# A change to a kernel

A Trainium2 kernel in Tile. Each change is traced through the code before it is run; then its result is given, and at the end why.

## The inputs

From the reference program:

~~~python
kernel_name = 'mk_cond_seq_d1_seqx_r2_a9e13e'
_drawn_inputs = setup_inputs
def setup_inputs(seed: int=0):
    np.random.seed(seed)
    _w = jnp.asarray
    def _rec_inputs():
        import jax
        import jax.numpy as jnp
        _rk = jax.random.key(seed)
        x = 7.22e-05 + 1 * jax.random.normal(jax.random.fold_in(_rk, 1), (2, 2048, 512), jnp.float32)
        _lenS = 2048 - jax.random.randint(jax.random.fold_in(_rk, 7), (2,), 0, max(1, 2048 // 4) + 1, jnp.int32)
        _lenS2 = 2048 - jax.random.randint(jax.random.fold_in(_rk, 8), (2,), 0, max(1, 2048 // 4) + 1, jnp.int32)
        cond_1024 = 0.0061147 + 1.02565 * jax.random.normal(jax.random.fold_in(_rk, 11), (2, 512), jnp.float32)
        return (x, cond_1024)
    x, cond_1024 = _rec_inputs()
    def _L0_cond_setup():
        import jax, jax.numpy as jnp
        import numpy as np
        DIM = 512
        FF_MULT = 2
        EPS = 1e-06
        def _ln(x):
            mu = jnp.mean(x, axis=-1, keepdims=True)
            var = jnp.mean(jnp.square(x - mu), axis=-1, keepdims=True)
            return (x - mu) * jax.lax.rsqrt(var + EPS)
        key = jax.random.key(seed)
        ks = jax.random.split(key, 12)
        b, n, d = (4, 1024, DIM)
        h = FF_MULT * d
        s = lambda fan_in: 1.0 / np.sqrt(fan_in)
        return {'x': jax.random.normal(ks[0], (b, n, d), jnp.float32), 't': jax.random.normal(ks[1], (b, d), jnp.float32), 'ada_w': jax.random.normal(ks[2], (d, 6 * d), jnp.float32) * s(d), 'ada_b': jnp.zeros((6 * d,), jnp.float32), 'ssm_w1': jax.random.normal(ks[3], (d, d), jnp.float32) * s(d), 'ssm_b1': jnp.zeros((d,), jnp.float32), 'ssm_w2': jax.random.normal(ks[4], (d, d), jnp.float32) * s(d), 'ssm_b2': jnp.zeros((d,), jnp.float32), 'ff_w1': jax.random.normal(ks[5], (d, h), jnp.float32) * s(d), 'ff_b1': jnp.zeros((h,), jnp.float32), 'ff_w2': jax.random.normal(ks[6], (h, d), jnp.float32) * s(h), 'ff_b2': jnp.zeros((d,), jnp.float32)}
    _L0_cond_all = _L0_cond_setup()
    _L0_cond_in = {k: v for k, v in _L0_cond_all.items() if k in ('ada_w', 'ada_b', 'ssm_w1', 'ssm_b1', 'ssm_w2', 'ssm_b2', 'ff_w1', 'ff_b1', 'ff_w2', 'ff_b2')}
    del _L0_cond_all
    return {'x': x, 'cond_1024': cond_1024, 'L0_cond_ada_w': _L0_cond_in['ada_w'], 'L0_cond_ada_b': _L0_cond_in['ada_b'], 'L0_cond_ssm_w1': _L0_cond_in['ssm_w1'], 'L0_cond_ssm_b1': _L0_cond_in['ssm_b1'], 'L0_cond_ssm_w2': _L0_cond_in['ssm_w2'], 'L0_cond_ssm_b2': _L0_cond_in['ssm_b2'], 'L0_cond_ff_w1': _L0_cond_in['ff_w1'], 'L0_cond_ff_b1': _L0_cond_in['ff_b1'], 'L0_cond_ff_w2': _L0_cond_in['ff_w2'], 'L0_cond_ff_b2': _L0_cond_in['ff_b2']}
def setup_inputs(seed=0):
    import zlib
    import numpy as np
    out = dict(_drawn_inputs(seed))
    spreads = {'L0_cond_ada_b': (0.0, 0.1),
     'L0_cond_ssm_b1': (0.0, 0.1),
     'L0_cond_ssm_b2': (0.0, 0.1),
     'L0_cond_ff_b1': (0.0, 0.1),
     'L0_cond_ff_b2': (0.0, 0.1)}
    factors = {}
    for name, (base, spread) in spreads.items():
        noise = np.random.default_rng([zlib.crc32(name.encode()), seed]).standard_normal(out[name].shape)
        drawn = base * np.exp(spread * noise) if base else spread * noise
        out[name] = jnp.asarray(drawn.astype(out[name].dtype))
    for name, factor in factors.items():
        out[name] = (out[name] * factor).astype(out[name].dtype)
    return out
~~~

## The kernel

This version passes the check below.

~~~python
from contextlib import ExitStack
import concourse.bass as bass
import concourse.tile as tile
from concourse import bass_isa, mybir
from concourse._compat import with_exitstack
from concourse.masks import make_identity
F32 = mybir.dt.float32
F32R = mybir.dt.float32r
AF = mybir.ActivationFunctionType
ALU = mybir.AluOpType
EPS = 1e-06
class InOrder:
    def __init__(self, tc, engine):
        self.tc, self.engine = tc, engine
    def __getattr__(self, name):
        make = getattr(self.engine, name)
        def issue(*args, **kwargs):
            ins = make(*args, **kwargs)
            if hasattr(ins, "ins"):
                self.tc.keep_in_program_order(ins)
            return ins
        return issue
def run(*jobs):
    jobs = list(jobs)
    while jobs:
        jobs = [job for job in jobs if next(job, job) is not job]
@with_exitstack
def kernel_body(
    ctx: ExitStack,
    tc: tile.TileContext,
    x: bass.AP,
    cond: bass.AP,
    ada_w: bass.AP,
    ada_b: bass.AP,
    w1: bass.AP,
    b1: bass.AP,
    w2: bass.AP,
    b2: bass.AP,
    fw1: bass.AP,
    fb1: bass.AP,
    fw2: bass.AP,
    fb2: bass.AP,
    out: bass.AP,
):
    nc = tc.nc
    pe, act, dve, pool, sp = (
        InOrder(tc, e) for e in (nc.tensor, nc.scalar, nc.vector, nc.gpsimd, nc.sync)
    )
    P = 128
    B, N, D = x.shape
    H = fw1.shape[1]
    KD = D // P
    KH = H // P
    C = 4
    TB = C * P
    NBLK = B * N // TB
    PER_B = N // TB
    NADA = ada_w.shape[1] // D
    const = ctx.enter_context(tc.tile_pool(name="const", bufs=1))
    dram = ctx.enter_context(tc.tile_pool(name="dram", bufs=1, space=bass.MemoryType.DRAM))
    gp = ctx.enter_context(tc.tile_pool(name="gate", bufs=1))
    big = ctx.enter_context(tc.tile_pool(name="big", bufs=5))
    work = ctx.enter_context(tc.tile_pool(name="work", bufs=1))
    small = ctx.enter_context(tc.tile_pool(name="small", bufs=2))
    stage_ctx = ctx.enter_context(ExitStack())
    stage = stage_ctx.enter_context(tc.tile_pool(name="stage", bufs=4))
    ps_h = ctx.enter_context(tc.tile_pool(name="ps_h", bufs=4, space=bass.MemoryType.PSUM))
    ps_o = ctx.enter_context(tc.tile_pool(name="ps_o", bufs=4, space=bass.MemoryType.PSUM))
    x_blk = x.flatten_outer_dims().rearrange("(i p c) d -> i p c d", p=P, c=C)
    out_blk = out.flatten_outer_dims().rearrange("(i p c) d -> i p c d", p=P, c=C)
    def big_tile(name):
        return big.tile([P, C, D], F32, tag="big", name=name)
    def stage_tile(name):
        return stage.tile([P, C, D], F32, tag="stage", name=name)
    def half_tile(name):
        return work.tile([P, D], F32, tag="xn", name=name, bufs=XN)
    def res_tile(name):
        return work.tile([P, D], F32, tag="res", name=name, bufs=2)
    XN, NN, NH = 3, 6, 3
    WARM = (6, 6, 16, 3)
    ident = const.tile([P, P], F32, tag="ident", name="ident")
    make_identity(nc, ident)
    mhalf = const.tile([P, C], F32, tag="mhalf", name="mhalf")
    pool.memset(mhalf, -0.5)
    one = const.tile([P, 1], F32, tag="one", name="one")
    pool.memset(one, 1.0)
    R_ADA = 0
    R_B1 = R_ADA + NADA * KD
    R_FB1 = R_B1 + KD
    ROWS = R_FB1 + KH
    crow = half_tile("crow")[: B * KD, :P]
    rows = half_tile("rows")[:R_B1, :P]
    brows = half_tile("brows")[: ROWS - R_B1, :P]
    sp.dma_start(out=crow, in_=cond.rearrange("b (k p) -> (b k) p", p=P))
    xs = {}
    def load_x(i, pieces=1):
        xs[i] = big_tile(f"x_{i}")
        n = C // pieces
        for c in range(0, C, n):
            sp.dma_start(out=xs[i][:, c : c + n, :], in_=x_blk[i][:, c : c + n, :])
    ada_k = ada_w.rearrange("(k p) n -> p k n", p=P)
    ada = {}
    def load_ada(g, t):
        ada[g] = t
        sp.dma_start(out=t, in_=ada_k[:, :, g * D : (g + 1) * D])
    def ada_tile(name):
        return work.tile([P, C, D], F32, tag="ada", name=name)
    def parts_of(name, w, where=const):
        shape = [P, w.shape[0] // P, w.shape[1]]
        return (
            where.tile(shape, F32R, tag=f"{name}_hi", name=f"{name}_hi"),
            where.tile(shape, F32R, tag=f"{name}_lo", name=f"{name}_lo"),
        )
    def split_w(t, both, r, n, engine=pool):
        hi, lo = (part[:, r, n] for part in both)
        act.activation(hi, t, AF.Copy)
        engine.tensor_tensor(lo, t, hi.bitcast(F32), ALU.subtract)
    def load_w(name, w, r, n, new, pieces=1):
        src = w.rearrange("(k p) n -> p k n", p=P)
        t = new(f"{name}_{r}_{n}")
        m = KD // pieces
        for k in range(0, KD, m):
            sp.dma_start(
                out=t[:, k : k + m, :], in_=src[:, r + k : r + k + m, n : n + D]
            )
        return [
            lambda k=k: split_w(t[:, k, :], parts[name], r + k, slice(n, n + D)) for k in range(KD)
        ]
    parts = {name: parts_of(name, w) for name, w in (("w1", w1), ("w2", w2), ("fw1", fw1))}
    first = [stage_tile("ada_a"), stage_tile("ada_b")]
    w1_t = stage_tile("w1_t")
    w1_k = w1.rearrange("(k p) n -> p k n", p=P)
    chunk = {}
    for kk in range(KD):
        chunk[kk] = first[kk // 2].rearrange("p c (h z) -> p (c h) z", z=P)
        chunk[kk] = chunk[kk][:, kk % 2 * 2 * KD : (kk % 2 + 1) * 2 * KD, :].rearrange(
            "p (g k) z -> p g k z", g=2
        )
        for g in range(2):
            n = g * D + kk * P
            sp.dma_start(out=chunk[kk][:, g], in_=ada_k[:, :, n : n + P])
        if kk == 0:
            sp.dma_start(out=rows, in_=ada_b.rearrange("(k p) -> k p", p=P))
            load_x(0, C)
        sp.dma_start(out=w1_t[:, kk, :], in_=w1_k[:, kk, :])
    sp.dma_start(out=brows[:KD, :], in_=b1.rearrange("(k p) -> k p", p=P))
    sp.dma_start(out=brows[KD:, :], in_=fb1.rearrange("(k p) -> k p", p=P))
    split_w2 = load_w("w2", w2, 0, 0, stage_tile, 2)
    load_x(1)
    load_ada(2, ada_tile("ada_2_0"))
    siluT = const.tile([P, KD, B], F32, tag="siluT", name="siluT")
    pt = ps_o.tile([P, 512], F32, tag="o", name="condT")
    pe.transpose(pt[:, : B * KD], crow, ident[: B * KD, : B * KD])
    act.activation(
        siluT.rearrange("p k b -> p b k"),
        pt[:, : B * KD].rearrange("p (b k) -> p b k", b=B),
        AF.Silu,
    )
    table = small.tile([P, 1], F32, tag="table", name="table", bufs=1)
    act.activation(table, one, AF.Gelu)
    warm = ps_h.tile([P, 512], F32, tag="h", name="warm")
    def warm_up(n):
        for _ in range(n):
            pe.matmul(warm[:, :P], ident, ident, start=True, stop=True)
    colsT = const.tile([P, ROWS], F32, tag="colsT", name="colsT")
    b1T = colsT[:, R_B1:R_FB1]
    fb1T = colsT[:, R_FB1:ROWS]
    adabT = colsT[:, R_ADA:R_B1].rearrange("p (g k) -> p g k", k=KD)
    def columns(t, r):
        pt = ps_o.tile([P, 512], F32, tag="o", name=f"rowsT_{r}")
        n = t.shape[0]
        pe.transpose(pt[:, :n], t, ident[:n, :n])
        act.copy(colsT[:, r : r + n], pt[:, :n])
    mods = {
        which: const.tile([P, 2, KD, B], F32, tag=f"mod{which}", name=f"mod{which}")
        for which in (1, 2)
    }
    gate, kept = {}, {}
    def partial(acc, src, b):
        for k in range(KD):
            if k == 0:
                dve.tensor_scalar(acc, src(k), siluT[:, k, b : b + 1], None, ALU.mult)
            else:
                dve.scalar_tensor_tensor(
                    acc, src(k), siluT[:, k, b : b + 1], acc, ALU.mult, ALU.add
                )
            yield
    def sums(name, acc, n, banks=ps_o, tag="o"):
        pm = banks.tile([P, 512], F32, tag=tag, name=f"pm_{name}")
        for j in range(n):
            pe.matmul(
                pm[:, j : j + 1], acc[:, j * P : (j + 1) * P], one, start=True, stop=True
            )
        return pm
    def first_modulation(kk):
        acc = res_tile(f"acc_{kk}")[:, : 2 * P]
        job = partial(
            acc.rearrange("p (g z) -> p g z", g=2), lambda k: chunk[kk][:, :, k, :], 0
        )
        def rest():
            pm = sums(f"mod1_{kk}", acc, 2)
            for g in range(2):
                act.activation(
                    mods[1][:, g, kk, 0:1],
                    pm[:, g : g + 1],
                    AF.Identity,
                    bias=adabT[:, g, kk : kk + 1],
                )
        return job, rest
    def ada_partial(g, b):
        acc = work.tile([P, D], F32, tag="acc", name=f"acc_{g}_{b}", bufs=1)
        return acc, partial(acc, lambda k: ada[g][:, k, :], b)
    def second_modulation(g):
        acc, job = ada_partial(g, 0)
        def rest():
            pm = sums(f"mod2_{g}", acc, KD, ps_h, "h")
            dve.tensor_tensor(mods[2][:, g - 3, :, 0], pm[:, :KD], adabT[:, g, :], ALU.add)
        return job, rest
    def add_all(out, acc):
        pool.partition_all_reduce(out, acc, P, bass_isa.ReduceOp.add)
    def new_gate(which, b):
        return gp.tile([P, 2, D], F32, tag=f"gate{which}", name=f"gate{which}_{b}")
    def make_gate(which, g, b, acc, t, n):
        add_all(t[:, 0, :], acc)
        row, row2 = half_tile(f"adab_{g}_{b}")[:n], half_tile(f"bias_{g}_{b}")[:n]
        sp.dma_start(
            out=row, in_=ada_b[g * D : (g + 1) * D].unsqueeze(0).to_broadcast([n, D])
        )
        sp.dma_start(out=row2, in_=(b2, fb2)[which - 1].unsqueeze(0).to_broadcast([n, D]))
        def rest():
            dve.tensor_tensor(t[:n, 0, :], t[:n, 0, :], row, ALU.add)
            dve.tensor_tensor(t[:n, 1, :], t[:n, 0, :], row2, ALU.mult)
        return rest
    def first_gate(which, g):
        gate[which] = new_gate(which, 0)
        acc, job = ada_partial(g, 0)
        return job, lambda: make_gate(which, g, 0, acc, gate[which], P)
    def later(b):
        for g in range(NADA):
            load_ada(g, ada_tile(f"ada_{g}_{b}"))
            yield
            acc, job = ada_partial(g, b)
            run(job)
            which = 1 + g // 3
            if g % 3 == 2:
                t = ada[g][:, :2, :]
                rest = make_gate(which, g, b, acc, t, 1)
                yield
                rest()
                kept[which, b] = dram.tile([1, 2, D], F32, tag=f"g{g}_{b}", name=f"g{g}_{b}")
                sp.dma_start(out=kept[which, b], in_=t[:1])
            else:
                row = half_tile(f"mrow_{g}_{b}")
                add_all(row, acc)
                yield
                row = row.rearrange("p (k z) -> p k z", z=P)
                diag = res_tile(f"diag_{g}_{b}").rearrange("p (k z) -> p k z", z=P)
                eye = ident.unsqueeze(1).to_broadcast([P, KD, P])
                dve.tensor_tensor(diag, row, eye, ALU.mult)
                col = small.tile([P, KD], F32, tag="mcol", name=f"mcol_{g}_{b}")
                dve.tensor_reduce(col, diag, mybir.AxisListType.X, ALU.add)
                dve.tensor_tensor(
                    mods[which][:, g % 3, :, b], col, adabT[:, g, :], ALU.add
                )
    def load_gate(which, b):
        gate[which] = new_gate(which, b)
        sp.dma_start(out=gate[which], in_=kept[which, b].to_broadcast([P, 2, D]))
    stat, raw, transit = {}, {}, {}
    def stats(i, which, pieces=1):
        xt = xs[i]
        st = small.tile([P, C, nc.vector.BN_STATS_DIM], F32, tag="st", name=f"st{which}_{i}")
        mv = small.tile([P, C, nc.vector.BN_AGGR_DIM], F32, tag="mv", name=f"mv{which}_{i}")
        ve = small.tile([P, C], F32, tag="ve", name=f"ve{which}_{i}")
        rstd = small.tile([P, C], F32, tag="rstd", name=f"rstd{which}_{i}")
        stat[i, which] = mv, rstd
        n = C // pieces
        for c in range(C + 1):
            if c < C:
                dve.bn_stats(st[:, c, :], xt[:, c, :])
                yield
            if c:
                dve.bn_aggr(mv[:, c - 1, :], st[:, c - 1, :])
                yield
                if c % n == 0:
                    s = slice(c - n, c)
                    dve.tensor_scalar(ve[:, s], mv[:, s, 1], EPS, None, ALU.add)
                    pool.tensor_tensor(rstd[:, s], ve[:, s], mhalf[:, s], ALU.pow)
                    yield
    def norm(i, which, c, t):
        mv, rstd = stat[i, which]
        dve.tensor_scalar(
            t, xs[i][:, c, :], mv[:, c, 0:1], rstd[:, c : c + 1], ALU.subtract, ALU.mult
        )
    def transposed(i, which):
        t = big_tile(f"T{which}_{i}").rearrange("p j z -> p (j z)")
        tv = t.rearrange("p (j c k t) -> p c k j t", j=4, c=C, k=KD)
        for c in range(C):
            xn = half_tile(f"xn{which}_{i}_{c}")
            norm(i, which, c, xn)
            dve.transpose(tv[:, c], xn.rearrange("p (k j t) -> p k j t", j=4, t=32))
            if c == C // 2 - 1:
                yield
        d = dram.tile([4, P, TB], F32, tag="T", name=f"D{which}_{i}", bufs=2)
        sp.dma_start(
            out=d.rearrange("j p z -> p j z"), in_=t.rearrange("p (j z) -> p j z", j=4)
        )
        transit[i, which] = d
    def arrived(i, which):
        d = transit.pop((i, which))
        r = big_tile(f"raw{which}_{i}")
        for j in range(4):
            sp.dma_start(
                out=r[32 * j : 32 * (j + 1)], in_=d[j].rearrange("(q f) z -> f q z", f=32)
            )
        r = r.rearrange("p q (c k t) -> p k c q t", c=C, k=KD)
        raw[i, which] = [r[:, k] for k in range(KD)]
    def add_bias(i, which):
        for c in range(C):
            pool.tensor_tensor(xs[i][:, c, :], xs[i][:, c, :], gate[which][:, 1, :], ALU.add)
    def split(name, tag, bufs, shape, make):
        f = work.tile([P, TB], F32, tag="f", name=f"f_{name}", bufs=2)
        hi = work.tile([P, TB], F32R, tag=f"{tag}hi", name=f"hi_{name}", bufs=bufs)
        lo = work.tile([P, TB], F32R, tag=f"{tag}lo", name=f"lo_{name}", bufs=bufs)
        make(shape(hi))
        make(shape(f))
        dve.tensor_tensor(lo, f, hi.bitcast(F32), ALU.subtract)
        return hi, lo
    ns = {}
    def modulated(i, which, k):
        b = i // PER_B
        src = raw[i, which][k]
        flat = len(src.shape) == 2
        shift, scale = (mods[which][:, s, k, b : b + 1] for s in range(2))
        ns[i, which, k] = split(
            f"n{which}_{i}_{k}",
            "n",
            NN,
            lambda o: o if flat else o.rearrange("p (c q t) -> p c q t", c=C, q=4),
            lambda o: act.activation(o, src, AF.Identity, bias=shift, scale=scale),
        )
    W = {1: ("w1", "w2", b1T, AF.Gelu), 2: ("fw1", "fw2", fb1T, AF.Gelu_apprx_tanh)}
    hs, phs, pos = {}, {}, {}
    def hidden(i, which, m, k, passes=(0, 1)):
        whi, wlo = parts[W[which][0]]
        if k == 0 and 0 in passes:
            phs[m] = ps_h.tile([P, TB], F32, tag="h", name=f"ph{which}_{i}_{m}")
        ph, cols = phs[m], slice(m * P, (m + 1) * P)
        nhi, nlo = ns[i, which, k]
        if 0 in passes:
            pe.matmul(ph, whi[:, k, cols], nhi, start=(k == 0), stop=False)
            pe.matmul(ph, wlo[:, k, cols], nhi, start=False, stop=False)
        if 1 in passes:
            pe.matmul(ph, whi[:, k, cols], nlo, start=False, stop=(k == KD - 1))
    def gelu(i, which, m):
        _, _, bT, func = W[which]
        ph = phs.pop(m)
        hs[i, which, m] = split(
            f"h{which}_{i}_{m}",
            "h",
            NH,
            lambda o: o,
            lambda o: act.activation(o, ph, func, bias=bT[:, m : m + 1]),
        )
    def units(which):
        return KD if which == 1 else KH
    def second(i, which, m, slots=range(C)):
        whi, wlo = parts[W[which][1]]
        last = m == units(which) - 1
        hhi, hlo = hs[i, which, m]
        for c in slots:
            if m == 0:
                pos[i, which, c] = ps_o.tile([P, D], F32, tag="o", name=f"po{which}_{i}_{c}")
            po, cols = pos[i, which, c], slice(c * P, (c + 1) * P)
            pe.matmul(po, hhi[:, cols], whi[:, m, :], start=(m == 0), stop=False)
            pe.matmul(po, hhi[:, cols], wlo[:, m, :], start=False, stop=False)
        for c in slots:
            po, cols = pos[i, which, c], slice(c * P, (c + 1) * P)
            pe.matmul(po, hlo[:, cols], whi[:, m, :], start=False, stop=last)
    def residual(i, which):
        ts = {}
        for c in range(C + 1):
            if c < C:
                ts[c] = res_tile(f"res{which}_{i}_{c}")
                dve.tensor_tensor(ts[c], pos.pop((i, which, c)), gate[which][:, 0, :], ALU.mult)
                yield
            if c:
                c = c - 1
                dve.tensor_tensor(xs[i][:, c, :], xs[i][:, c, :], ts[c], ALU.add)
                if which == 2 and c % 2:
                    s = slice(c - 1, c + 1)
                    sp.dma_start(out=out_blk[i][:, s, :], in_=xs[i][:, s, :])
                yield
    def transposed_pe(i, which, banks, tag):
        xn = big_tile(f"xn{which}_{i}")
        def norms():
            for c in range(C):
                norm(i, which, c, xn[:, c, :])
                yield
        def tile_of(k):
            pt = banks.tile([P, TB], F32, tag=tag, name=f"pt{which}_{i}_{k}")
            for c in range(C):
                pe.transpose(
                    pt[:, c * P : (c + 1) * P], xn[:, c, k * P : (k + 1) * P], ident
                )
            raw.setdefault((i, which), {})[k] = pt
        return norms(), tile_of
    job, rest = first_modulation(0)
    next(job)
    next(job)
    warm_up(WARM[0])
    columns(rows, R_ADA)
    run(job, stats(0, 1, 2))
    for g in (1, 4):
        dve.tensor_scalar(adabT[:, g, :], adabT[:, g, :], 1.0, None, ALU.add)
    warm_up(WARM[1])
    rest()
    warm_up(WARM[2])
    norms, tile_of = transposed_pe(0, 1, ps_o, "o")
    next(norms)
    next(norms)
    split_w(w1_t[:, 0, :], parts["w1"], 0, slice(0, D), dve)
    run(norms)
    tile_of(0)
    warm_up(WARM[3])
    for k in range(KD):
        last = k == KD - 1
        if not last:
            job, rest = first_modulation(k + 1)
            run(job)
        modulated(0, 1, k)
        if not last:
            split_w(w1_t[:, k + 1, :], parts["w1"], k + 1, slice(0, D), dve)
        if k in (1, 2):
            split_w2.pop(0)()
            split_w2.pop(0)()
        for m in range(KD):
            hidden(0, 1, m, k, (0,))
            if not last and m == (3 if k == 0 else 1):
                tile_of(k + 1)
                rest()
                if k == KD - 2:
                    columns(brows, R_B1)
            if last and m % 2:
                for mm in (m - 1, m):
                    hidden(0, 1, mm, k, (1,))
        if not last:
            for m in range(KD):
                hidden(0, 1, m, k, (1,))
        if k == KD - 2:
            run(stats(1, 1))
    todo = load_w("fw1", fw1, 0, 0, stage_tile)
    load_ada(3, stage_tile("ada_3_0"))
    load_ada(4, stage_tile("ada_4_0"))
    todo += load_w("fw1", fw1, 0, D, stage_tile)
    gelu(0, 1, 0)
    norms, tile_of = transposed_pe(1, 1, ps_h, "h")
    run(norms)
    gelu(0, 1, 1)
    second(0, 1, 0)
    tile_of(0)
    tile_of(1)
    job, rest_of_gate = first_gate(1, 2)
    gelu(0, 1, 2)
    run(job)
    rest_of_gate = rest_of_gate()
    load_ada(5, ada_tile("ada_5_0"))
    fw2_todo = load_w("fw2", fw2, 0, 0, big_tile)
    fw2_todo += load_w("fw2", fw2, KD, 0, big_tile)
    second(0, 1, 1)
    tile_of(2)
    tile_of(3)
    gelu(0, 1, 3)
    modulated(1, 1, 0)
    modulated(1, 1, 1)
    second(0, 1, 2)
    modulated(1, 1, 2)
    modulated(1, 1, 3)
    rest_of_gate()
    add_bias(0, 1)
    job, rest = second_modulation(3)
    run(job)
    second(0, 1, 3)
    for _ in range(KD):
        todo.pop(0)()
    run(residual(0, 1))
    seq = []
    for i in range(NBLK):
        if i + 1 < NBLK:
            seq.append((i + 1, 1))
        seq.append((i, 2))
    pending = None
    steps = later(1)
    for j, (i, which) in enumerate(seq):
        K = units(which)
        nxt = seq[j + 1] if j + 1 < len(seq) else None
        for m in range(K):
            for k in range(KD):
                hidden(i, which, m, k)
            if j == 0:
                if m == 0:
                    rest()
                    job, rest = second_modulation(4)
                    run(stats(0, 2))
                if m == 3:
                    tile_of(2)
                    tile_of(3)
            gelu(i, which, m)
            if pending is not None:
                second(*pending)
                pi, pw, pm = pending
                if pm == units(pw) - 1:
                    run(residual(pi, pw))
                    if pw == 2 and pi + 3 < NBLK:
                        load_x(pi + 3)
            pending = (i, which, m)
            if j == 0:
                if m == 0:
                    run(job)
                if m == 1:
                    norms, tile_of = transposed_pe(0, 2, ps_h, "h")
                    run(norms)
                    add_bias(1, 1)
                    for _ in range(KD):
                        todo.pop(0)()
                if m == 2:
                    rest()
                    tile_of(0)
                    tile_of(1)
                    stage_ctx.close()
                    parts["fw2"] = parts_of(
                        "fw2", fw2, ctx.enter_context(tc.tile_pool(name="fw2", bufs=1))
                    )
                if m >= 2:
                    for k in range(2 * m - 4, 2 * m - 2):
                        modulated(0, 2, k)
                if m == 3:
                    job, rest_of_gate = first_gate(2, 5)
                    run(job)
                    rest_of_gate = rest_of_gate()
                    load_x(2)
                    fw2_todo.pop(0)()
                    fw2_todo.pop(0)()
            if j == 1:
                if m == 1:
                    rest_of_gate()
                if fw2_todo:
                    fw2_todo.pop(0)()
            if m == 1 and i == PER_B:
                load_gate(which, 1)
            if j and m == 2:
                add_bias(i, which)
            if which == 1:
                if j and m >= 2:
                    for k in range(2 * m - 4, 2 * m - 2):
                        modulated(i - 1, 2, k)
                if j and m >= 1:
                    next(steps, None)
                continue
            late = i + 2 < NBLK
            if late:
                if m == 1:
                    run(stats(i + 2, 1))
                    moves = transposed(i + 2, 1)
                    next(moves)
                if m == 2:
                    next(moves, None)
                    arrived(i + 2, 1)
                    run(stats(i + 1, 2))
                if m >= 4:
                    modulated(i + 2, 1, m - 4)
                if m == 4:
                    moves = transposed(i + 1, 2)
                    next(moves)
                if m == 5:
                    next(moves, None)
                if m == K - 1:
                    arrived(i + 1, 2)
                if m in (3, 6, 7):
                    next(steps, None)
            elif i + 1 < NBLK:
                if m == 0:
                    run(stats(i + 1, 2))
                if m == 1:
                    moves = transposed(i + 1, 2)
                    next(moves)
                if m == 2:
                    next(moves, None)
                    arrived(i + 1, 2)
                if m >= 6:
                    for k in range(2 * m - 12, 2 * m - 10):
                        modulated(i + 1, 2, k)
    second(*pending)
    run(residual(*pending[:2]))
_INS = [
    "x",
    "cond_1024",
    "L0_cond_ada_w",
    "L0_cond_ada_b",
    "L0_cond_ssm_w1",
    "L0_cond_ssm_b1",
    "L0_cond_ssm_w2",
    "L0_cond_ssm_b2",
    "L0_cond_ff_w1",
    "L0_cond_ff_b1",
    "L0_cond_ff_w2",
    "L0_cond_ff_b2",
]
_OUTS = [((2, 2048, 512), "float32")]
def kernel(**inputs):
    import numpy as _np
    import concourse.bacc as _bacc
    import concourse.tile as _tile
    from concourse import mybir as _mybir
    from concourse.bass_utils import run_bass_kernel_spmd as _run
    nc = _bacc.Bacc("TRN2", target_bir_lowering=False, num_devices=1)
    arrays, args = {}, []
    for name in _INS:
        a = _np.ascontiguousarray(inputs[name])
        arrays[f"in_{name}_dram"] = a
        args.append(
            nc.dram_tensor(
                f"in_{name}_dram", a.shape, _mybir.dt.from_np(a.dtype), kind="ExternalInput"
            ).ap()
        )
    for i, (shape, dtype) in enumerate(_OUTS):
        dt = _mybir.dt.from_np(_np.dtype(dtype))
        args.append(nc.dram_tensor(f"out_{i}_dram", shape, dt, kind="ExternalOutput").ap())
    with _tile.TileContext(nc) as tc:
        kernel_body(tc, *args)
    r = _run(nc, [arrays], core_ids=[0])
    got = tuple(r.results[0][f"out_{i}_dram"] for i in range(len(_OUTS)))
    return got[0]
~~~

## The check

Each version is built for the chip and then run in the instruction-level simulator with its race detector on. The run must end, and the outputs must be finite and agree with the reference within bounds. A version can fail by a data race, a semaphore race, a deadlock, NaN or inf, wrong values, a read of memory that it has not written, or a refusal by the build. The simulator fills memory that was never written with NaN and refuses most reads of bytes that still belong to an earlier tile. Tile gives a tile its slot at its first write; tiles of one tag take their slots in the order in which the code first writes them, while other ready work may be reordered; a deadlock over slots is found when the kernel is built. The race detector takes semaphore waits and drains, with what follows from them, as order. Queue order serves between TensorE's matmuls and transposes, except in the row-tile case below; on another engine it does not order a compute instruction's write after an earlier compute instruction's read, whatever the distance. It also counts as data races, when nothing orders them, two engines on one PSUM bank and 32-partition quadrant, reads included; two matmuls from different row tiles of one tiling mode into one bank and quadrant; and two Pool instructions in which different Q7 cores both read or both write the same 16 partitions, the cores being counted from each operand's start partition. A wait on an engine's compute instruction covers its earlier compute instructions. Most reads of SBUF or PSUM bytes last written under another tensor's name are refused, padding included.

## Change 1, to the kernel above

~~~diff
--- before.py
+++ after.py
@@ -73,11 +73,9 @@
     def stage_tile(name):
         return stage.tile([P, C, D], F32, tag="stage", name=name)
     def half_tile(name):
-        return work.tile([P, D], F32, tag="xn", name=name, bufs=XN)
-    def res_tile(name):
-        return work.tile([P, D], F32, tag="res", name=name, bufs=2)
-    XN, NN, NH = 3, 6, 3
-    WARM = (6, 6, 16, 3)
+        return work.tile([P, D], F32, tag="half", name=name, bufs=5)
+    NN, NH = 6, 3
+    WARM = (8, 8, 2)
     ident = const.tile([P, P], F32, tag="ident", name="ident")
     make_identity(nc, ident)
     mhalf = const.tile([P, C], F32, tag="mhalf", name="mhalf")
@@ -136,12 +134,12 @@
         chunk[kk] = chunk[kk][:, kk % 2 * 2 * KD : (kk % 2 + 1) * 2 * KD, :].rearrange(
             "p (g k) z -> p g k z", g=2
         )
+        if kk == 0:
+            load_x(0, C)
+            sp.dma_start(out=rows, in_=ada_b.rearrange("(k p) -> k p", p=P))
         for g in range(2):
             n = g * D + kk * P
             sp.dma_start(out=chunk[kk][:, g], in_=ada_k[:, :, n : n + P])
-        if kk == 0:
-            sp.dma_start(out=rows, in_=ada_b.rearrange("(k p) -> k p", p=P))
-            load_x(0, C)
         sp.dma_start(out=w1_t[:, kk, :], in_=w1_k[:, kk, :])
     sp.dma_start(out=brows[:KD, :], in_=b1.rearrange("(k p) -> k p", p=P))
     sp.dma_start(out=brows[KD:, :], in_=fb1.rearrange("(k p) -> k p", p=P))
@@ -193,12 +191,27 @@
             )
         return pm
     def first_modulation(kk):
-        acc = res_tile(f"acc_{kk}")[:, : 2 * P]
-        job = partial(
-            acc.rearrange("p (g z) -> p g z", g=2), lambda k: chunk[kk][:, :, k, :], 0
-        )
+        if kk == 0:
+            job = None
+        else:
+            acc = half_tile(f"acc_{kk}")[:, : 2 * P]
+            job = partial(
+                acc.rearrange("p (g z) -> p g z", g=2), lambda k: chunk[kk][:, :, k, :], 0
+            )
         def rest():
-            pm = sums(f"mod1_{kk}", acc, 2)
+            if kk == 0:
+                pm = ps_o.tile([P, 512], F32, tag="o", name=f"pm_mod1_{kk}")
+                for g in range(2):
+                    for k in range(KD):
+                        pe.matmul(
+                            pm[:, g : g + 1],
+                            chunk[kk][:, g, k, :],
+                            siluT[:, k, 0:1],
+                            start=(k == 0),
+                            stop=(k == KD - 1),
+                        )
+            else:
+                pm = sums(f"mod1_{kk}", acc, 2)
             for g in range(2):
                 act.activation(
                     mods[1][:, g, kk, 0:1],
@@ -254,7 +267,7 @@
                 add_all(row, acc)
                 yield
                 row = row.rearrange("p (k z) -> p k z", z=P)
-                diag = res_tile(f"diag_{g}_{b}").rearrange("p (k z) -> p k z", z=P)
+                diag = half_tile(f"diag_{g}_{b}").rearrange("p (k z) -> p k z", z=P)
                 eye = ident.unsqueeze(1).to_broadcast([P, KD, P])
                 dve.tensor_tensor(diag, row, eye, ALU.mult)
                 col = small.tile([P, KD], F32, tag="mcol", name=f"mcol_{g}_{b}")
@@ -376,20 +389,17 @@
         for c in slots:
             po, cols = pos[i, which, c], slice(c * P, (c + 1) * P)
             pe.matmul(po, hlo[:, cols], whi[:, m, :], start=False, stop=last)
-    def residual(i, which):
+    def residual(i, which, slots=range(C)):
         ts = {}
-        for c in range(C + 1):
-            if c < C:
-                ts[c] = res_tile(f"res{which}_{i}_{c}")
-                dve.tensor_tensor(ts[c], pos.pop((i, which, c)), gate[which][:, 0, :], ALU.mult)
-                yield
-            if c:
-                c = c - 1
-                dve.tensor_tensor(xs[i][:, c, :], xs[i][:, c, :], ts[c], ALU.add)
-                if which == 2 and c % 2:
-                    s = slice(c - 1, c + 1)
-                    sp.dma_start(out=out_blk[i][:, s, :], in_=xs[i][:, s, :])
-                yield
+        for c in slots:
+            ts[c] = half_tile(f"res{which}_{i}_{c}")
+            dve.tensor_tensor(ts[c], pos.pop((i, which, c)), gate[which][:, 0, :], ALU.mult)
+        yield
+        for c in slots:
+            dve.tensor_tensor(xs[i][:, c, :], xs[i][:, c, :], ts[c], ALU.add)
+            if which == 2 and (c % 2 or len(slots) == 1):
+                s = slice(c + 1 - min(len(slots), 2), c + 1)
+                sp.dma_start(out=out_blk[i][:, s, :], in_=xs[i][:, s, :])
     def transposed_pe(i, which, banks, tag):
         xn = big_tile(f"xn{which}_{i}")
         def norms():
@@ -404,24 +414,19 @@
                 )
             raw.setdefault((i, which), {})[k] = pt
         return norms(), tile_of
-    job, rest = first_modulation(0)
-    next(job)
-    next(job)
     warm_up(WARM[0])
     columns(rows, R_ADA)
-    run(job, stats(0, 1, 2))
     for g in (1, 4):
-        dve.tensor_scalar(adabT[:, g, :], adabT[:, g, :], 1.0, None, ALU.add)
+        act.activation(adabT[:, g, :], adabT[:, g, :], AF.Identity, bias=one)
     warm_up(WARM[1])
+    run(stats(0, 1, 2))
+    _, rest = first_modulation(0)
     rest()
+    norms, tile_of = transposed_pe(0, 1, ps_o, "o")
+    run(norms)
+    split_w(w1_t[:, 0, :], parts["w1"], 0, slice(0, D), dve)
+    tile_of(0)
     warm_up(WARM[2])
-    norms, tile_of = transposed_pe(0, 1, ps_o, "o")
-    next(norms)
-    next(norms)
-    split_w(w1_t[:, 0, :], parts["w1"], 0, slice(0, D), dve)
-    run(norms)
-    tile_of(0)
-    warm_up(WARM[3])
     for k in range(KD):
         last = k == KD - 1
         if not last:
@@ -447,36 +452,39 @@
             for m in range(KD):
                 hidden(0, 1, m, k, (1,))
         if k == KD - 2:
-            run(stats(1, 1))
+            job = stats(1, 1)
+            for _ in range(3):
+                next(job)
     todo = load_w("fw1", fw1, 0, 0, stage_tile)
     load_ada(3, stage_tile("ada_3_0"))
     load_ada(4, stage_tile("ada_4_0"))
     todo += load_w("fw1", fw1, 0, D, stage_tile)
+    run(job)
+    job, rest_of_gate = first_gate(1, 2)
+    run(job)
+    rest_of_gate = rest_of_gate()
     gelu(0, 1, 0)
     norms, tile_of = transposed_pe(1, 1, ps_h, "h")
     run(norms)
     gelu(0, 1, 1)
     second(0, 1, 0)
-    tile_of(0)
-    tile_of(1)
-    job, rest_of_gate = first_gate(1, 2)
     gelu(0, 1, 2)
-    run(job)
-    rest_of_gate = rest_of_gate()
     load_ada(5, ada_tile("ada_5_0"))
     fw2_todo = load_w("fw2", fw2, 0, 0, big_tile)
     fw2_todo += load_w("fw2", fw2, KD, 0, big_tile)
     second(0, 1, 1)
-    tile_of(2)
-    tile_of(3)
+    tile_of(0)
+    tile_of(1)
     gelu(0, 1, 3)
     modulated(1, 1, 0)
     modulated(1, 1, 1)
+    rest_of_gate()
+    add_bias(0, 1)
     second(0, 1, 2)
+    tile_of(2)
+    tile_of(3)
     modulated(1, 1, 2)
     modulated(1, 1, 3)
-    rest_of_gate()
-    add_bias(0, 1)
     job, rest = second_modulation(3)
     run(job)
     second(0, 1, 3)
@@ -500,21 +508,27 @@
                 if m == 0:
                     rest()
                     job, rest = second_modulation(4)
-                    run(stats(0, 2))
                 if m == 3:
                     tile_of(2)
                     tile_of(3)
-            gelu(i, which, m)
+            done = None
             if pending is not None:
                 second(*pending)
                 pi, pw, pm = pending
                 if pm == units(pw) - 1:
-                    run(residual(pi, pw))
-                    if pw == 2 and pi + 3 < NBLK:
-                        load_x(pi + 3)
+                    done = residual(pi, pw)
+                    next(done)
+            gelu(i, which, m)
+            if done is not None:
+                run(done)
+                if pw == 2 and pi + 3 < NBLK:
+                    load_x(pi + 3)
             pending = (i, which, m)
+            if (i, which) == seq[-1] and m == K - 2:
+                held, pending = pending, None
             if j == 0:
                 if m == 0:
+                    run(stats(0, 2))
                     run(job)
                 if m == 1:
                     norms, tile_of = transposed_pe(0, 2, ps_h, "h")
@@ -543,8 +557,9 @@
             if j == 1:
                 if m == 1:
                     rest_of_gate()
-                if fw2_todo:
-                    fw2_todo.pop(0)()
+                for _ in range(2):
+                    if fw2_todo:
+                        fw2_todo.pop(0)()
             if m == 1 and i == PER_B:
                 load_gate(which, 1)
             if j and m == 2:
@@ -589,8 +604,10 @@
                 if m >= 6:
                     for k in range(2 * m - 12, 2 * m - 10):
                         modulated(i + 1, 2, k)
-    second(*pending)
-    run(residual(*pending[:2]))
+    for c in range(C):
+        for p in (held, pending):
+            second(*p, [c])
+        run(residual(*p[:2], [c]))
 _INS = [
     "x",
     "cond_1024",
~~~

### Trace

1. The diff, hunk by hunk.
   - `half_tile`: tag `xn` (3 slots) and tag `res` (2 slots) become one tag `half` with 5 slots of [128, 512] F32. `WARM` becomes three counts.
   - Prologue DMA order: x block 0 and `rows` now precede the first `chunk`.
   - `first_modulation(0)`: DVE partial sums become eight PE matmuls with N=1 into one `ps_o` bank. Other `acc_{kk}` tiles use tag `half`.
   - `later`: `diag` takes tag `half`.
   - `residual`: all `ts` multiplies of its `slots` come first, then one `yield`, then all adds and stores.
   - Prologue: `adabT` plus one moves to ACT; warm-ups, stats and the norms are reordered.
   - After k = 2: `stats(1, 1)` is split 3 steps and the rest; `first_gate(1, 2)` moves earlier; `tile_of` and `rest_of_gate()` move.
   - Main loop: `second` and the residual multiplies come before `gelu`, the adds after it; `stats(0, 2)` moves; `held` is added.
   - `fw2_todo`: two pops per m at j = 1.
   - Tail: per-c `second` for `held` and `pending`, then `residual(..., [c])`.

2. Space. Old `xn` was 3 × 2 KiB and `res` 2 × 2 KiB per partition; new `half` is 5 × 2 KiB. The total is unchanged at 10 KiB, so allocation size raises no refusal.

3. Modulation 0 by matmul. `chunk[kk][:, g, k, :]` is [128 rows of d, 128 columns], with rhs `siluT[:, k, 0:1]` of [128, 1]. The output is column g, partition = output feature, summed over k = 0..3. Both operands are F32 in SBUF and the output is PSUM. Does the `start` of group g = 1 spoil group g = 0 in the same bank? The groups run one after the other; group 0 is complete, and a first matmul clears written bits, not data, as the Trainium skill's PSUM page states. The values match the former sum.

4. ACT plus one. `act.activation(adabT[:, g, :], adabT[:, g, :], AF.Identity, bias=one)` reads columns written by `columns(rows, R_ADA)`, emitted just before. `one` is a [128, 1] memset tile. The operand forms are legal, and `adabT` groups 1 and 4 are scales, as before.

5. Early `half` slots. First writes: `crow`, `rows`, `brows`, then `acc_1`, `acc_2`, `acc_3`. `crow` is released by its transpose and `rows` by `columns`. `brows` is read at k = 2 by `columns(brows, R_B1)`. At k = 0, `acc_1` has a free slot (3 used), `acc_2` likewise. `acc_3` arrives at k = 2 when `crow` and `rows` are long gone. These fit in five.

6. First gate. `first_gate(1, 2)` writes `adab_2_0` and `bias_2_0` through `make_gate`: two slots live until `rest_of_gate()`. In between, `transposed_pe` writes only a `big` tile, and `gelu`, `second` and `modulated` use other tags. `rest_of_gate()` is emitted before `second(0, 1, 2)`. Then `run(residual(0, 1))` takes four slots with nothing else live that needs a later DVE instruction. Four of five fit.

7. PSUM in that stretch. `ps_h` holds ph0..ph3. `tile_of(0)` and `tile_of(1)` need banks released by gelu 0 and gelu 1, both emitted earlier on ACT. `tile_of(2)` and `tile_of(3)` come after gelu 2 and gelu 3. `ps_o` has four `pos` banks, taken after the modulation-time tiles are consumed. No cycle shows here.

8. Second gate. `seq` starts (1, 1), (0, 2), (2, 1), (1, 2). At j = 0, m = 3 the code runs `job, rest_of_gate = first_gate(2, 5)`, `run(job)`, `rest_of_gate = rest_of_gate()`. The last call writes `row` and `row2`: `half_tile(f"adab_{g}_{b}")[:n]` and `half_tile(f"bias_{g}_{b}")[:n]`, with n = 128. Their only readers are the two DVE `tensor_tensor` in `rest()`, called at `if j == 1: if m == 1: rest_of_gate()`. So two `half` slots stay taken through j = 1, m = 0.

9. What does j = 1, m = 0 write in tag `half`? `pending` is (1, 1, 3), and `pm == units(pw) - 1` gives 3 == 3. So `done = residual(pi, pw)`, then `next(done)`. The generator runs `for c in slots:` over c = 0..3, writing `ts[0]`, `ts[1]`, `ts[2]`, `ts[3]`, all before the `yield`. Live count: `adab_5_0`, `bias_5_0`, ts0, ts1, ts2 = 5. `ts[3]` is a sixth.

10. Can any of the five be freed before the `ts[3]` multiply?
    - ts0..ts2 are read only by `dve.tensor_tensor(xs[i][:, c, :], xs[i][:, c, :], ts[c], ALU.add)`, emitted after the `yield` by `run(done)`.
    - `adab_5_0` and `bias_5_0` are read only by DVE instructions at m = 1.
    - Could the scheduler lift one of those above the blocked multiply? `dve` is an `InOrder` wrapper: each instruction goes through `self.tc.keep_in_program_order(ins)`, so they follow the `ts[3]` multiply.
    - Could the two gate DMAs take their slots later than the ts tiles? Tiles of one tag are first written in code order, and the DMAs are written earlier.

    The multiply waits for a release that depends on DVE instructions behind it. That is a cycle on every schedule. The former code kept `res` on its own two slots and interleaved each add after the next multiply, so it never met this.

11. The same shape recurs in `later(1)`. For g = 2 and g = 5, `make_gate` takes two slots, and `rest()` runs at the next step. A four-tile residual between those steps would again ask for six. The first cycle comes earlier.

12. Remaining places. Moving `gelu` after `second` leaves at most three `hs` parts, since `second(m - 1)` is issued before gelu m. At the tail, `held` = (7, 2, 6) and `pending` = (7, 2, 7) are both set at the last sequence entry. For each c, m = 6 then m = 7 are accumulated, with `last` true only for m = 7. The single-slot residual stores `slice(c, c + 1)`. Two `fw2_todo` pops per m drain the list sooner; after j = 0 took two, six remain and they are used by j = 1, m = 2. Their order against `second` for (0, 2) holds: parts k = 0, 1 are split at j = 0, and k = 2, 3 at j = 1, m = 0, before their use at m = 3 or later.

13. Weighing. The modulation matmuls, the tail and the PSUM order hold up. The certain fault is the slot demand of six on five `half` slots at j = 1, m = 0. It depends on no timing and arises while slots are assigned, before the simulator could report any race or value. The forecast is a deadlock found at build.

Verdict before the run: it deadlocks (chance of passing: 3 in 100).

### Result

The version deadlocked.

~~~text
DeadlockException: Deadlock detected!
Tile res1_1_3_797 (needed by I-798, InstTensorTensor from kernel.py::18) is waiting for a slot of tag 'half' of pool 'work' (bufs=5); all of that tag's slots are held by adab_5_0_756, bias_5_0_757, res1_1_0_791, res1_1_1_793, res1_1_2_795.
Tile po2_0_3_835 (needed by I-836, InstMatmult from kernel.py::18) is waiting for a slot of tag 'o' of pool 'ps_o' (bufs=4); all of that tag's slots are held by po1_1_3_601, po2_0_0_826, po2_0_1_829, po2_0_2_832.
If the tiles on a line above must be live at the same time, raise bufs= for their tag or give some of them another tag.
  line 645, in kernel: with _tile.TileContext(nc) as tc:
~~~

## Trying a fix

Steps 8 to 10 found this fault: `res1_1_3_797` is the sixth tile for the five `half` slots, behind `adab_5_0_756`, `bias_5_0_757` and three residual tiles. The same slip sits in `later(1)`: its sixth call at j = 2 and twelfth at j = 4 hold such pairs over the next m = 0 residual.

~~~diff
--- before.py
+++ after.py
@@ -512,4 +512,6 @@
                     tile_of(2)
                     tile_of(3)
+            if j == 1 and m == 0:
+                rest_of_gate()
             done = None
             if pending is not None:
@@ -556,6 +558,4 @@
                     fw2_todo.pop(0)()
             if j == 1:
-                if m == 1:
-                    rest_of_gate()
                 for _ in range(2):
                     if fw2_todo:
@@ -569,5 +569,5 @@
                     for k in range(2 * m - 4, 2 * m - 2):
                         modulated(i - 1, 2, k)
-                if j and m >= 1:
+                if j:
                     next(steps, None)
                 continue
~~~

The gate rows are read before the j = 1 residual. With a fourth step in each `which == 1` block, calls 6 and 7 both fall in j = 2 and calls 12 and 13 in j = 4; only `row` of g = 4, taken by call 10, crosses a residual: one plus four is five. No space is added. The risk is an ordering fault further on that the deadlock hid, or a cycle through the earlier `ada` loads; neither shows in the recount. Chance of passing: 86 in 100.

The patched version passed the check.

The pass confirms that no slot cycle is left and the values hold; the patched version was not run on a chip. The patch cures the fault, giving up part of the room between the gate's loads and their first reader. Writing `row` and `row2` inside `rest()` is another place. The `later` hunk was not tested alone. "in each `which == 1` block" is false: `if j:` leaves j = 0 without a step.

## Why change 1 failed

A slot returns only after every accessor of its tile, and first writes within a tag keep code order, so no tile may need a slot whose release stands behind its own writer on an ordered engine. The rule rests on the check's terms for slots and on the `InOrder` wrapper, which keeps the DVE instructions in program order. Before the change `rest_of_gate()` was as late, but the residual used tag `res`, adding after each next multiply.

On a chip. The build stops while the instructions are being ordered, so no program exists and nothing reaches a chip.

The trace in hindsight. The forecast was right, and steps 8 to 10 decided it. The message's PSUM line is a consequence that the trace did not list: the blocked multiply is the reader that frees the bank. Step 11's recurrence is real by recount, though the build stopped before showing it: `later(1)` calls `make_gate` for g = 2 at j = 2, m = 3, the residual follows at j = 3, m = 0, and `rest()` comes only at j = 3, m = 3. The patched version brings both calls into j = 2, and those of g = 5 into j = 4. In step 12, "`second(m - 1)` is issued before gelu m" is false at the last m of (7, 2): `second` for `held` (m = 6) comes after gelu 7. Only two `hs` parts are live there, so the bound of three holds.

To carry over. When two tags are merged, or a loop is changed to write all its tiles before reading any, count the live tiles of the tag at each such loop, including tiles held across iterations by a deferred call whose readers come after the loop's writes, in the order of an engine or by dependence.
